# A change to a kernel

A Trainium2 kernel in raw Bass. Each change is traced through the code before it is run; then its result is given, and at the end why.

## The reference

~~~python
import numpy as np
import jax
import jax.numpy as jnp
def _softmax(x, axis=-1):
    return jax.nn.softmax(x, axis=axis)
def _gelu(x):
    return jax.nn.gelu(x, approximate=True)
def _silu(x):
    return jax.nn.silu(x)
def _sigmoid(x):
    return jax.nn.sigmoid(x)
def _layernorm(x, axis=-1, eps=1e-05):
    m = jnp.mean(x, axis=axis, keepdims=True)
    v = jnp.var(x, axis=axis, keepdims=True)
    return (x - m) / jnp.sqrt(v + eps)
def _scatter_add(tgt, idx, src, axis=0):
    return tgt.at[idx].add(src)
def _segment_sum(src, seg, n):
    return jax.ops.segment_sum(src, seg, n)
kernel_name = 'mk_adaln_d1_jaxref_r8_2445a7'
def setup_inputs(seed: int=0):
    np.random.seed(seed)
    _w = jnp.asarray
    def _L0_attn_setup():
        import jax, jax.numpy as jnp
        import numpy as np
        EPS = 1e-15
        HEAD_DIM = 32
        PAD_VAL = 1.0
        key = jax.random.key(seed)
        k1, k2, k3, k4 = jax.random.split(key, 4)
        B, N, C = (2, 512, 256)
        s = 1.0 / np.sqrt(C).astype(np.float32)
        x = jax.random.normal(k1, (B, N, C), jnp.float32)
        w_qkv = jax.random.normal(k2, (3 * C, C), jnp.float32) * s
        w_proj = jax.random.normal(k3, (C, C), jnp.float32) * s
        b_proj = jax.random.normal(k4, (C,), jnp.float32) * 0.01
        return {'x': x, 'w_qkv': w_qkv, 'w_proj': w_proj, 'b_proj': b_proj}
    _L0_attn_in = _L0_attn_setup()
    def _L0_ffn_setup():
        import jax, jax.numpy as jnp
        import numpy as np
        H = 256
        M = 176
        E = 32
        TOPK = 6
        G = 8
        TOPK_G = 4
        SH = 2
        B, S = (1, 128)
        key = jax.random.key(seed)
        ks = jax.random.split(key, 9)
        sc = 0.02
        return {'x': jax.random.normal(ks[0], (B, S, H), dtype=jnp.float32), 'w_router': jax.random.normal(ks[1], (H, E), dtype=jnp.float32) * sc, 'corr_bias': jax.random.normal(ks[2], (E,), dtype=jnp.float32) * 0.1, 'gate_w': jax.random.normal(ks[3], (E, H, M), dtype=jnp.float32) * sc, 'up_w': jax.random.normal(ks[4], (E, H, M), dtype=jnp.float32) * sc, 'down_w': jax.random.normal(ks[5], (E, M, H), dtype=jnp.float32) * sc, 'sh_gate_w': jax.random.normal(ks[6], (H, M * SH), dtype=jnp.float32) * sc, 'sh_up_w': jax.random.normal(ks[7], (H, M * SH), dtype=jnp.float32) * sc, 'sh_down_w': jax.random.normal(ks[8], (M * SH, H), dtype=jnp.float32) * sc}
    _L0_ffn_in = _L0_ffn_setup()
    _L0_c = _w((lambda *s: np.random.randn(*s).astype(np.float32) * 0.05)(2, 256))
    _L0_wmod = _w((lambda *s: np.random.randn(*s).astype(np.float32) * 0.05)(256, 6 * 256) * 256 ** (-0.5))
    _d = {'L0_attn_x': _L0_attn_in['x'], 'L0_attn_w_qkv': _L0_attn_in['w_qkv'], 'L0_attn_w_proj': _L0_attn_in['w_proj'], 'L0_attn_b_proj': _L0_attn_in['b_proj'], 'L0_ffn_w_router': _L0_ffn_in['w_router'], 'L0_ffn_corr_bias': _L0_ffn_in['corr_bias'], 'L0_ffn_gate_w': _L0_ffn_in['gate_w'], 'L0_ffn_up_w': _L0_ffn_in['up_w'], 'L0_ffn_down_w': _L0_ffn_in['down_w'], 'L0_ffn_sh_gate_w': _L0_ffn_in['sh_gate_w'], 'L0_ffn_sh_up_w': _L0_ffn_in['sh_up_w'], 'L0_ffn_sh_down_w': _L0_ffn_in['sh_down_w'], 'L0_c': _L0_c, 'L0_wmod': _L0_wmod}
    _x0 = _d['L0_attn_x']
    _d['L0_attn_x'] = jax.random.normal(jax.random.fold_in(jax.random.key(seed), 1), (2, 1024, 256), dtype=_x0.dtype)
    del _x0
    return _d
def reference(L0_attn_x, L0_attn_w_qkv, L0_attn_w_proj, L0_attn_b_proj, L0_ffn_w_router, L0_ffn_corr_bias, L0_ffn_gate_w, L0_ffn_up_w, L0_ffn_down_w, L0_ffn_sh_gate_w, L0_ffn_sh_up_w, L0_ffn_sh_down_w, L0_c, L0_wmod):
    def _L0_attn_ref(x, w_qkv, w_proj, b_proj):
        import jax, jax.numpy as jnp
        import numpy as np
        EPS = 1e-15
        HEAD_DIM = 32
        PAD_VAL = 1.0
        B, N, C = x.shape
        d = HEAD_DIM
        h = C // d
        qkv = (x @ w_qkv.T).reshape(B, N, 3, C)
        q, k, v = (qkv[:, :, 0], qkv[:, :, 1], qkv[:, :, 2])
        def to_heads(t):
            return t.reshape(B, N, h, d).transpose(0, 2, 3, 1)
        q = jax.nn.relu(to_heads(q))
        k = jax.nn.relu(to_heads(k))
        v = to_heads(v)
        v_pad = jnp.pad(v, ((0, 0), (0, 0), (0, 1), (0, 0)), constant_values=PAD_VAL)
        vk = jnp.einsum('bhen,bhdn->bhed', v_pad, k)
        out = jnp.einsum('bhed,bhdn->bhen', vk, q)
        out = out[:, :, :-1] / (out[:, :, -1:] + EPS)
        out = out.reshape(B, C, N).transpose(0, 2, 1)
        return out @ w_proj.T + b_proj
    def _L0_ffn_ref(x, w_router, corr_bias, gate_w, up_w, down_w, sh_gate_w, sh_up_w, sh_down_w):
        import jax, jax.numpy as jnp
        import numpy as np
        H = 256
        M = 176
        E = 32
        TOPK = 6
        G = 8
        TOPK_G = 4
        SH = 2
        B, S = (1, 128)
        b, s, h = x.shape
        xf = x.reshape(-1, h)
        T = xf.shape[0]
        logits = xf @ w_router
        scores = jax.nn.sigmoid(logits)
        sfc = scores + corr_bias
        grp = sfc.reshape(T, G, E // G)
        top2, _ = jax.lax.top_k(grp, 2)
        group_scores = top2.sum(-1)
        _, gidx = jax.lax.top_k(group_scores, TOPK_G)
        group_mask = jax.nn.one_hot(gidx, G, dtype=jnp.float32).sum(axis=1) > 0
        score_mask = jnp.repeat(group_mask, E // G, axis=1)
        masked = jnp.where(score_mask, sfc, -jnp.inf)
        _, topk_idx = jax.lax.top_k(masked, TOPK)
        topk_w = jnp.take_along_axis(scores, topk_idx, axis=1)
        combine = jnp.zeros((T, E), dtype=x.dtype).at[jnp.arange(T)[:, None], topk_idx].add(topk_w)
        g = jnp.einsum('th,ehm->etm', xf, gate_w)
        u = jnp.einsum('th,ehm->etm', xf, up_w)
        eo = jnp.einsum('etm,emh->eth', jax.nn.silu(g) * u, down_w)
        routed = jnp.einsum('te,eth->th', combine, eo)
        shared = jax.nn.silu(xf @ sh_gate_w) * (xf @ sh_up_w) @ sh_down_w
        return (routed + shared).reshape(b, s, h)
    x = L0_attn_x
    mod = (_silu(L0_c) @ L0_wmod).reshape(L0_c.shape[0], 6, 1, -1)
    sa, ca, ga, sb, cb, gb = (mod[:, 0], mod[:, 1], mod[:, 2], mod[:, 3], mod[:, 4], mod[:, 5])
    ga = (2 * (ga >= 0) - 1) * jnp.maximum(jnp.abs(ga), 0.25)
    gb = (2 * (gb >= 0) - 1) * jnp.maximum(jnp.abs(gb), 0.25)
    h = _layernorm(x, axis=-1) * (1 + ca) + sa
    x = x + ga * _L0_attn_ref(h, L0_attn_w_qkv, L0_attn_w_proj, L0_attn_b_proj)
    h = _layernorm(x, axis=-1) * (1 + cb) + sb
    x = x + gb * _L0_ffn_ref(h, L0_ffn_w_router, L0_ffn_corr_bias, L0_ffn_gate_w, L0_ffn_up_w, L0_ffn_down_w, L0_ffn_sh_gate_w, L0_ffn_sh_up_w, L0_ffn_sh_down_w)
    return x
_drawn_inputs = setup_inputs
def setup_inputs(seed=0):
    import zlib
    import numpy as np
    out = dict(_drawn_inputs(seed))
    spreads = {}
    factors = {'L0_attn_w_qkv': 4.927,
     'L0_attn_w_proj': 4.499,
     'L0_attn_b_proj': 8.0,
     'L0_ffn_w_router': 8.0,
     'L0_ffn_corr_bias': 8.0,
     'L0_ffn_gate_w': 8.0,
     'L0_ffn_up_w': 8.0,
     'L0_ffn_down_w': 8.0,
     'L0_ffn_sh_gate_w': 8.0,
     'L0_ffn_sh_up_w': 8.0,
     'L0_ffn_sh_down_w': 8.0,
     'L0_c': 3.778,
     'L0_wmod': 3.798}
    for name, (base, spread) in spreads.items():
        noise = np.random.default_rng([zlib.crc32(name.encode()), seed]).standard_normal(out[name].shape)
        drawn = base * np.exp(spread * noise) if base else spread * noise
        out[name] = jnp.asarray(drawn.astype(out[name].dtype))
    for name, factor in factors.items():
        out[name] = (out[name] * factor).astype(out[name].dtype)
    return out
~~~

## The kernel

This version passes the check below. Parts that the changes do not touch are left out, as marked.

~~~python
def build_block(nc, x_in, w_qkv, w_proj, b_proj, w_router, corr_bias, gate_w, up_w, down_w,
                sh_gate_w, sh_up_w, sh_down_w, cond, w_mod, out):
# ... lines 3 to 9 stand in the diff
    T = B * N
    NT = T // P
    TB = NT // B
    GT = 4
    NG = TB // GT
    W = GT * P
    KC = C // P
# ... lines 17 to 20 left out
    E, _, M = gate_w.shape
    M2 = 2 * M
    KD = M // 2
    SM = sh_gate_w.shape[1]
    SC = [(a, min(P, SM - a)) for a in range(0, SM, P)]
    TOPK, G, TOPG = 6, 8, 4
# ... lines 27 to 29 left out
    FEWEST = T * TOPK // P // 4 - 1
    MAP_W = P + 8
    XW = C + 2 * E
    REC = E + 1
    PAIR_ROWS = T * E
# ... lines 35 to 39 left out
    with ctx:
        def sb(name, shape, dt=f32):
            return ctx.enter_context(nc.sbuf_tensor(name, shape, dt))
        def sem(name):
            return ctx.enter_context(nc.semaphore(name))
# ... lines 45 to 52 left out
        pair_rows = nc.dram_tensor("pair_rows", (PAIR_ROWS, XW), f32).ap()
# ... lines 54 to 63 left out
        XH = sb("XH", [P, NT, XW])
        X = XH[:, :, 0:C]
# ... lines 66 to 68 left out
        h2T = tok_buf[:, :].rearrange("p (b k n) -> p b k n", b=B, k=KC)
# ... lines 70 to 77 left out
        rows_i = sb("rows_i", [P, NT, TOPK], i32)
        ident = sb("ident", [P, P])
# ... lines 80 to 84 left out
        rstd2 = sb("rstd2", [P, NT])
        minus_half = sb("minus_half", [P, TB])
        modT = sb("modT", [P, 4, B])
        mapf = sb("mapf", [P, 5])
        block = sb("block", [P, 3])
        part = shared_part(down, 2 * E * C)
        wmod_sb = part(KC * 6 * C).rearrange("p (k n) -> p k n", k=KC)
        csT = part(KC * B).rearrange("p (k b) -> p k b", k=KC)
        csB = part(KC * B * P).rearrange("p (k b n) -> p k b n", k=KC, b=B)
# ... lines 94 to 96 left out
        wpT = part(B * KC * C).rearrange("p (b k o) -> p b k o", b=B, k=KC)
        gate_rows = part(B * C)
        gb = gate_rows.rearrange("p (b c) -> p b c", b=B)
        rows = part(B * 4 * C).rearrange("p (b r c) -> p b r c", b=B, r=4)
        bga = part(B * C).rearrange("p (b c) -> p b c", b=B)
# ... lines 102 to 109 left out
        c_row = oT[0:B, 0].rearrange("p k n -> p (k n)")
        part = shared_part(gate_up[:, EARLY * KC * M2:], (E - EARLY) * KC * M2)
# ... lines 112 to 117 left out
        ones_bf = part(P // 2).bitcast(bf16)
        weighed = part(GT * TOPK * E).rearrange("p (i k e) -> p i k e", i=GT, k=TOPK)
        more = part(E * NT).rearrange("p (e n) -> p e n", e=E)
# ... lines 121 to 126 stand in the diff
        before = part(GT * E).rearrange("p (e i) -> p e i", i=GT)
        pair = part(4 * GT * G).rearrange("p (a m h) -> p a m h", a=2, h=2)
        gs = part(TB * G).rearrange("p (i g) -> p i g", i=TB)
        gmask = part(TB * G).rearrange("p (i g) -> p i g", i=TB)
        top = part(TB * 8).rearrange("p (i k) -> p i k", i=TB)
        top_f = part(TB * 8).rearrange("p (i k) -> p i k", i=TB)
# ... lines 133 to 139 stand in the diff
        yw = part(R * C).rearrange("p (s c) -> p s c", s=R)
        act_g = part(2 * M).rearrange("p (s m) -> p s m", s=2)
        act = part(2 * M).rearrange("p (s m) -> p s m", s=2)
        rec = part(R * REC).rearrange("p (s w) -> p s w", s=R)
        pair_weight = part(R)
        map_i = down[96:97, 0:2 * MAP_W + 1].bitcast(i32)
        assert KD <= 96
        gb_again = gate_up[:, 2 * NT * C:2 * NT * C + B * C].rearrange("p (b c) -> p b c", b=B)
        sums = gate_up[:, 0:2 * NT * C].rearrange("p (a i c) -> p a i c", a=2, i=NT)
        banks = [ctx.enter_context(nc.psum_tensor(f"bank{i}", [P, 512], f32)) for i in range(8)]
        filled = [sem(f"bank{i}_filled") for i in range(8)]
        drained = [sem(f"bank{i}_drained") for i in range(8)]
        ld_c, ld_mod, ld_qkv, ld_proj, ld_route, ld_sh = (sem("ld_" + n) for n in ("c", "mod", "qkv", "proj", "route", "shared"))
        ld_mod_rows = sem("ld_mod_rows")
        ld_x = [sem(f"ld_x{i}") for i in range(NT // GT)]
        ld_early, ld_late = sem("ld_early_weights"), sem("ld_late_weights")
        consts, ident_ready = sem("constants_ready"), sem("identity_ready")
        pool_passed = sem("pool_passed_waits")
        dve_own, pool_own = sem("dve_own_steps"), sem("pool_own_steps")
# ... lines 159 to 165 stand in the diff
        zeros_ready, sums_clear, heads_clear = sem("zeros_ready"), sem("token_sums_clear"), sem("segment_heads_clear")
        dest_ready = sem("destinations_ready")
        sh_stored = [sem(f"shared_rows_stored{s}") for s in range(2)]
        mapf_ready = sem("map_columns_ready")
        gb_ready, gb_stored, gb_back = sem("gate_rows_ready"), sem("gate_rows_stored"), sem("gate_rows_back")
        rec_loaded = [sem(f"block_records_loaded{s}") for s in range(R)]
# ... lines 172 to 179 stand in the diff
        pool_added, out_ready, stored = sem("gpsimd_sums_added"), sem("out_ready"), sem("out_stored")
        use = {}
        uses = [0] * 8
# ... lines 183 to 271 left out
        def of(key):
            return banks[use[key][0]]
# ... lines 274 to 286 left out
        def await_computed(eng, key):
            eng.wait_ge(full(key), use[key][1])
        def await_read(eng, key):
            eng.wait_ge(free(key), use[key][1])
        def wait(eng, s, value):
            if not isinstance(value, int) or value > 0:
                eng.wait_ge(s, value)
# ... lines 294 to 303 left out
        def blocks(eng, step):
# ... lines 305 to 308 left out
            with eng.Fori(0, (TURNS - FEWEST) // 2) as two:
                turn = two * 2 + FEWEST
# ... lines 311 to 318 left out
        def _(sp):
# ... lines 320 to 323 left out
            sp.dma_start(X[:, 0:GT, :], x_v[:, 0, 0:GT, :]).then_inc(ld_x[0], 16)
            sp.dma_start(X[:, GT:2 * GT, :], x_v[:, 0, GT:2 * GT, :]).then_inc(ld_x[1], 16)
# ... lines 326 to 328 left out
            for g in range(2, NT // GT):
                sp.dma_start(X[:, g * GT:(g + 1) * GT, :], x_v[:, g // NG, g % NG * GT:(g % NG + 1) * GT, :]).then_inc(ld_x[g], 16)
# ... lines 331 to 334 left out
            for m, (a, n) in enumerate(SC):
# ... lines 336 to 346 left out
            sp.dma_start(pair_rows.rearrange("(r e) w -> r e w", e=E)[0:P],
                         zeros[:, :].unsqueeze(1).broadcast_to([P, E, XW])).then_inc(heads_clear, 16)
            sp.wait_ge(gb_ready, B)
            sp.dma_start(gb_dram, gate_rows[0:1, :]).then_inc(gb_stored, 16)
            for b in range(B):
                for g in range(NG):
                    for i in range(GT - 2, GT):
                        await_read(sp, ("proj", b, g * GT + i))
                    t = b * TB + g * GT
                    sp.dma_start(x1_tiles[:, b, g * GT:(g + 1) * GT, :], X[:, t:t + GT, :]).then_inc(x1_stored[t // GT], 16)
            sp.wait_ge(h2_ready, NT)
# ... lines 358 to 362 left out
            sp.wait_ge(recs_ready, 2 * B)
            sp.wait_ge(mapf_ready, 1)
            load_gate_up(EARLY, E, ld_late)
# ... lines 366 to 372 stand in the diff
            for c in range(R):
                load_rows(c, cols[c])
            def step(turn, last):
                cols = load_values(sp, SP, 1, turn, 0)
# ... lines 377 to 385 stand in the diff
                            sp.wait_ge(dest_ready, n + 2 - R)
                        load_records((c + 1) % R, cols[c + 1])
                if isinstance(turn, int) and turn == 0:
                    for g in range(NT // GT):
                        t = g * GT
                        sp.dma_start(X[:, t:t + GT, :], x1_tiles[:, t // TB, t % TB:t % TB + GT, :]).then_inc(x1_back, 16)
# ... lines 392 to 406 left out
            for g in range(NT // OT):
                t = g * OT
                sp.wait_ge(out_ready, g + 1)
                sp.dma_start(out_v[:, t // TB, t % TB:t % TB + OT, :], X[:, t:t + OT, :]).then_inc(stored, 16)
            sp.wait_ge(stored, 16 * NT // OT)
        @program.gpsimd
        def _(pool):
# ... lines 414 to 419 left out
            link(nc.gpsimd.memset(ident[:, :], 0.0))
            nc.gpsimd.affine_select(out=ident[:, :], in_=ident[:, :], compare_op=ALU.not_equal, fill=1.0,
# ... lines 422 to 439 left out
            link(nc.gpsimd.memset(XH[:, :, C + E:XW], 0.0))
            for b in range(B):
                last = nc.gpsimd.iota(XH[:, b * TB:(b + 1) * TB, C + E:C + E + 1].bitcast(i32), [[1, TB]],
# ... lines 443 to 453 left out
            for t in range(NT):
                pool.wait_ge(xn_ready, t + 1)
                nc.gpsimd.tensor_tensor(X[:, t, :], X[:, t, :], bga[:, t // TB, :], ALU.add).then_inc(xb_ready, 1)
            def second_deviation(b, g):
                a = b * TB + g * GT
                pool.wait_ge(var2_ready, a + GT)
                power(rstd2[:, a:a + GT], mv2[:, a:a + GT, 1], GT).then_inc(rstd2_ready, 1)
            def dispatch(a, z):
# ... lines 462 to 470 stand in the diff
            dispatch(0, 25)
            second_deviation(1, 0)
# ... lines 473 to 478 left out
            def scatter(c, n, turns):
                pool.wait_ge(y_scaled, n + 1)
                pool.wait_ge(dest_ready, n + 1)
                wait(pool, scattered[(c - 2) % R], 16 * turns)
                pool.sem_inc(pool_passed, 1)
                nc.gpsimd.indirect_dma_start(
                    out=token_sums[c % 2], out_offset=bass.IndirectOffsetOnAxis(ap=dest[:, c:c + 1], axis=0),
                    in_=yw[:, c, :], in_offset=None, bounds_check=T - 1, oob_is_err=False,
                    compute_op=ALU.add).then_inc(scattered[c], 16)
            def step(turn, last):
                for c in range(R):
                    n = R * turn + c
                    if not first(n):
                        scatter((c - 1) % R, n - 1, turn + (c == R - 1))
                    if last and c == R - 1:
                        scatter(c, n, turn + 1)
# ... lines 495 to 500 left out
        def _(act_e):
            ps = await_result(act_e, ("c",))
            nc.scalar.activation(csT, ps[:, 0:KC * B].rearrange("p (k b) -> p k b", k=KC),
                                 ACT.Silu).then_inc(free(("c",)), 1)
            for g in range(2 * KC):
                key = ("wT", g)
                ps = await_result(act_e, key)
                n = 3 * C // 2
                nc.scalar.activation(wT[:, g // 2, (g % 2) * n:(g % 2 + 1) * n], ps[:, 0:n], ACT.Copy).then_inc(free(key), 1)
            def tokens(b, g):
                for k in range(KC):
                    key = ("hT", b, g, k)
                    ps = await_result(act_e, key)
                    if b == 0 and g == 0 and k == 0:
                        await_read(act_e, ("modT",))
                    nc.scalar.activation(hT[:, k, :], ps[:, :], ACT.Identity, bias=modT[:, k, b:b + 1],
                                         scale=modT[:, KC + k, b:b + 1]).then_inc(free(key), 1)
            def queries(b, g, k):
                key = ("q", b, g, k)
                ps = await_result(act_e, key)
                if b >= 1:
                    await_computed(act_e, ("o", b - 1, (g + 1) * GT - 1))
# ... lines 523 to 527 left out
            def tile(b, i):
                t = b * TB + i
                key = ("kv", b, i)
                ps = await_result(act_e, key)
                if t >= 2:
                    if (t - 2) % TB == TB - 1:
                        await_computed(act_e, ("vk", (t - 2) // TB, KC - 1))
                    else:
                        act_e.wait_ge(kv_used, t - 1 - (t - 2) // TB)
                if t == 0:
                    act_e.wait_ge(consts, 4)
                nc.scalar.activation(kk[:, t % 2, :], ps[:, 0:C], ACT.Relu)
                nc.scalar.activation(vv[:, t % 2, :, 0:HD], ps[:, C:2 * C].rearrange("p (h e) -> p h e", h=NH),
                                     ACT.Copy).then_inc(free(key), 1)
# ... lines 542 to 544 left out
            def attend(b):
                for i in range(TB):
                    key = ("oT", b, i)
                    ps = await_result(act_e, key)
                    if i >= 2:
                        await_computed(act_e, ("proj", b, i - 2))
                    nc.scalar.activation(oT[:, i % 2], ps[:, 0:C].rearrange("p (k n) -> p k n", k=KC),
                                         ACT.Copy).then_inc(free(key), 1)
# ... lines 553 to 563 left out
            def turned(b, g):
                for k in range(KC):
                    key = ("h2T", b, g, k)
                    ps = await_result(act_e, key)
                    nc.scalar.activation(h2T[:, b, k, g * W:(g + 1) * W], ps[:, :], ACT.Copy).then_inc(free(key), 1)
            def scores(b, g):
                key = ("router", b, g)
                ps = await_result(act_e, key)
# ... lines 572 to 577 stand in the diff
                    ps = await_result(act_e, key)
                    if (b, g) != (0, 0) and m == 0:
                        await_computed(act_e, ("sd", b, g * GT - 1) if g else ("sd", b - 1, TB - 1))
                    nc.scalar.activation(sT[0:n, m, :], ps[0:n, :], ACT.Silu).then_inc(free(key), 1)
            def shared_rows(b, g):
                for i in range(g * GT, (g + 1) * GT):
                    t = b * TB + i
                    key = ("sd", b, i)
                    ps = await_result(act_e, key)
                    if t == 0:
                        act_e.wait_ge(sums_clear, 16)
                        act_e.wait_ge(heads_clear, 16)
                    wait(act_e, sh_stored[t % 2], 16 * (t // 2))
                    nc.scalar.activation(sh_rows[:, t % 2, :], ps[:, 0:C], ACT.Copy).then_inc(free(key), 1)
                    await_read(act_e, key)
                    act_e.dma_start(sums_v[0][:, b, i, :], sh_rows[:, t % 2, :]).then_inc(sh_stored[t % 2], 16)
            head(0, 0)
            tiles(0, 0)
            head(0, 1)
            tiles(0, 1)
            attend(0)
# ... lines 599 to 608 stand in the diff
            attend(1)
# ... lines 610 to 619 stand in the diff
            for g in range(NG):
                hidden(1, g)
                shared_rows(1, g)
            def silu(c, n):
                act_e.wait_ge(gu_done, n + 1)
                if not isinstance(n, int) or n >= 2:
                    act_e.wait_ge(act_done, n - 1)
                nc.scalar.activation(act_g[:, c % 2, :], banks[1 + c % 2][:, 0:M], ACT.Silu).then_inc(silu_done, 1)
            def copy_act(c, n):
                act_e.wait_ge(act_turned, n + 1)
                wait(act_e, y_done, n - 1)
                nc.scalar.activation(aT[0:KD, c % 2, :, :], banks[3][0:KD, 0:2 * P].rearrange("p (m n) -> p m n", m=2),
                                     ACT.Copy).then_inc(aT_copied, 1)
            def weigh(c, n):
                act_e.wait_ge(y_done, n + 1)
                act_e.wait_ge(weight_ready, n + 1)
                if not isinstance(n, int) or n >= R:
                    act_e.wait_ge(pool_passed, n - 1)
                nc.scalar.activation(yw[:, c, :], banks[4 + c % 2][:, 0:C], ACT.Copy,
                                     scale=pair_weight[:, c:c + 1]).then_inc(y_scaled, 1)
            await_read(act_e, ("map",))
            silu(0, 0)
            def step(turn, last):
                for c in range(R):
                    n = R * turn + c
# ... lines 645 to 651 left out
            blocks(act_e, step)
        @program.vector
        def _(dve):
# ... lines 655 to 665 left out
            def link_free(ins, key):
                ins.then_inc(free(key), 1)
                await_read(dve, key)
# ... lines 669 to 682 left out
            await_read(dve, ("c",))
            V.tensor_copy(csB, csT.unsqueeze(3).broadcast_to([P, KC, B, P])).then_inc(cs_ready, 1)
# ... lines 685 to 729 left out
            def tile_step(b, i):
# ... lines 731 to 735 left out
                if rows_here:
# ... lines 737 to 740 left out
                    V.tensor_tensor(X[:, t, :], ps[:, 0:C], X[:, t, :], ALU.add).then_inc(free(rows_key), 1)
# ... lines 742 to 744 left out
                if rows_here:
                    await_read(dve, rows_key)
                    statistics = mark(V.bn_stats(stats[:, t, :], X[:, t, :]))
                if heads_here:
                    after(inverse)
                    if i >= 2:
                        await_computed(dve, ("oT", b, i - 2))
                    V.tensor_tensor(o[:, i % 2, :].rearrange("p (h e) -> p h e", h=NH), heads[:, :, 0:HD],
                                    rden[:, i % 2, :].unsqueeze(2).broadcast_to([P, NH, HD]), ALU.mult).then_inc(free(heads_key), 1)
                if rows_here:
                    after(statistics)
                    V.bn_aggr(mv2[:, t, :], stats[:, t, :]).then_inc(var2_ready, 1)
            def second_norm(b, g):
                dve.wait_ge(rstd2_ready, b * NG + g + 1)
                dve.wait_ge(var2_ready, b * TB + (g + 1) * GT)
                dve.wait_ge(x1_stored[b * NG + g], 16)
                for i in range(g * GT, (g + 1) * GT):
                    t = b * TB + i
# ... lines 763 to 771 stand in the diff
            def choose(b, g):
                half = slice(g * GT, (g + 1) * GT)
                t = b * TB + g * GT
                shape = [P, GT, E]
                await_read(dve, ("router", b, g))
# ... lines 777 to 803 left out
                else:
                    await_computed(dve, ("ranks", 0, g))
# ... lines 806 to 815 left out
                dve.wait_ge(sel_ready, b * NG + g + 1)
# ... lines 817 to 829 left out
            def list_rows(b, g):
# ... lines 831 to 835 left out
                V.tensor_copy(rows_i[:, t:t + GT, :], top_f[:, half, 0:TOPK]).then_inc(recs_ready, 1)
# ... lines 837 to 839 left out
            def hidden(b, g):
                for m, (a, n) in enumerate(SC):
                    key = ("su", b, g, m)
                    ps = await_result(dve, key)
                    await_read(dve, ("sg", b, g, m))
# ... lines 845 to 862 left out
            link(V.tensor_reduce(seg[:, 0, :], more, AX.X, ALU.add))
# ... lines 864 to 867 left out
            link(V.tensor_reduce(mapf[:, 0:1], seg[:, 2, :], AX.X, ALU.add))
# ... lines 869 to 871 left out
            link(V.tensor_reduce(block[:, 0:1], seg[:, 0, :], AX.X, ALU.add))
            link(V.tensor_tensor(seg[:, 3, :], seg[:, 3, :], used[:, :], ALU.mult))
            link(V.tensor_reduce(block[:, 1:2], seg[:, 3, :], AX.X, ALU.add))
# ... lines 875 to 883 left out
            link(V.tensor_reduce(mapf[:, 2:3], seg[:, 3, 0:TURNS], AX.X, ALU.add))
# ... lines 885 to 887 left out
            await_computed(dve, ("map",))
# ... lines 889 to 894 left out
            link(V.scalar_tensor_tensor(out=own_expert, in0=own_expert, scalar=-float(2 * T), in1=ps[:, 0:P],
                                        op0=ALU.mult, op1=ALU.add))
            V.tensor_copy(map_i[0:1, 0:2 * MAP_W].rearrange("p (a n) -> p a n", a=2)[:, :, 1:P + 1],
# ... lines 898 to 908 stand in the diff
                    dve.wait_ge(act_turned, n - 1)
                V.tensor_tensor(act[:, c % 2, :], act_g[:, c % 2, :], banks[1 + c % 2][:, M:M2], ALU.mult).then_inc(act_done, 1)
            def pick_weight(c, turn, n):
                dve.wait_ge(rec_loaded[c], 16 * turn + 16)
                V.scalar_tensor_tensor(out=rec[:, c, 0:E], in0=iota_e[:, :], scalar=own_expert[:, bass.ds(n, 1)], in1=rec[:, c, 0:E],
                                       op0=ALU.is_equal, op1=ALU.mult,
                                       accum_out=pair_weight[:, c:c + 1]).then_inc(weight_ready, 1)
            def bound_tokens(c, n):
                if not isinstance(n, int) or n >= R:
                    dve.wait_ge(pool_passed, n - 1)
# ... lines 919 to 931 stand in the diff
                        bound_tokens((c - 1) % R, n - 1)
                    pick_weight(c, turn, n)
# ... lines 934 to 938 left out
            for g in range(NT // OT):
# ... lines 940 to 947 left out
                V.tensor_tensor(X[:, rows_g, :], X[:, rows_g, :], total, ALU.add).then_inc(out_ready, 1)
        @program.tensor
        def _(pe):
            mm = nc.tensor.matmul
            def turn(out_ap, in_ap):
                return nc.tensor.transpose(out_ap, in_ap, ident[:, :])
# ... lines 954 to 956 left out
            for k in range(KC):
                last = nc.tensor.transpose(ps[:, k * B:(k + 1) * B], c_row[:, k * P:(k + 1) * P], ident[0:B, 0:B])
            last.then_inc(full(("c",)), 1)
            pe.wait_ge(ld_qkv, 16)
            for g in range(2 * KC):
                ps = fill(pe, ("wT", g))
                for o3 in range(3):
                    last = turn(ps[:, o3 * P:(o3 + 1) * P], wqkv_raw[:, (g % 2) * 3 + o3, (g // 2) * P:(g // 2 + 1) * P])
                last.then_inc(full(("wT", g)), 1)
            pe.wait_ge(ld_mod, 16)
            await_read(pe, ("c",))
# ... lines 968 to 990 left out
            def drained_by(key):
                await_read(pe, key)
            def outer(b, i):
                t = b * TB + i
                drained_by(("kv", b, i))
                for k in range(KC):
                    if i == 0:
                        wait(pe, drained[6 + k], use[("vk", b, k)][1] - 1)
# ... lines 999 to 1004 left out
            def tokens(b, g):
                keys = [("hT", b, g, k) for k in range(KC)]
                for k in range(KC):
                    fill(pe, keys[k])
                for i in range(GT):
                    t = b * TB + g * GT + i
                    pe.wait_ge(xn_ready, t + 1)
                    for k in range(KC):
                        last = turn(of(keys[k])[:, i * P:(i + 1) * P], xn[:, t, k * P:(k + 1) * P])
                        if i == GT - 1:
                            last.then_inc(full(keys[k]), 1)
# ... lines 1016 to 1043 left out
            def attend(b):
                for k in range(KC):
                    drained_by(("vk", b, k))
                drained_by(("q", b, NG - 1, KC - 1))
                for i in range(TB + 2):
# ... lines 1049 to 1055 left out
                    if 1 <= i <= TB:
# ... lines 1057 to 1059 left out
                        for k in range(KC):
                            last = turn(ps[:, k * P:(k + 1) * P], o[:, (i - 1) % 2, k * P:(k + 1) * P])
# ... lines 1062 to 1080 left out
            def turn_h2(b, g):
                keys = [("h2T", b, g, k) for k in range(KC)]
                for k in range(KC):
                    fill(pe, keys[k])
# ... lines 1085 to 1091 stand in the diff
                key = ("router", b, g)
                fill(pe, key)
                if b == 0 and g == 0:
                    pe.wait_ge(ld_route, 32)
                for k in range(KC):
                    drained_by(("h2T", b, g, k))
                for i in range(GT):
                    a = (g * GT + i) * P
                    for k in range(KC):
                        last = mm(of(key)[:, i * E:(i + 1) * E], h2T[:, b, k, a:a + P], router[:, k, :],
                                  start=k == 0, stop=k == KC - 1)
                last.then_inc(full(key), 1)
            def ranks(b, g):
                pe.wait_ge(sel_ready, b * NG + g + 1)
# ... lines 1106 to 1115 left out
            def hidden(b, g):
                if b == 0 and g == 0:
                    pe.wait_ge(ld_sh, 16 * (2 + len(SC)))
                for m, (a, n) in enumerate(SC):
                    for s, name in enumerate(("sg", "su")):
                        key = (name, b, g, m)
                        ps = fill(pe, key)
                        for k in range(KC):
                            last = mm(ps[0:n, :], sh_gu[:, s, k, a:a + n], h2T[:, b, k, g * W:(g + 1) * W],
                                      start=k == 0, stop=k == KC - 1)
                        last.then_inc(full(key), 1)
            def shared_rows(b, g):
                for i in range(GT):
                    key = ("sd", b, g * GT + i)
                    ps = fill(pe, key)
                    for m, (a, n) in enumerate(SC):
                        if i == 0:
                            drained_by(("su", b, g, m))
# ... lines 1134 to 1176 left out
            mm(ps[:, 0:P], mapf[:, 0:1].broadcast_to([P, P]), ident[:, :], start=True, stop=True)
            mm(ps[0:1, P:2 * P], mapf[:, 1:2], ident[:, :], start=True, stop=True)
            for a in range(2):
                last = mm(ps[:, (2 + a) * P:(3 + a) * P], mapf[:, 3 + a:4 + a].broadcast_to([P, P]), ident[:, :],
# ... lines 1181 to 1183 left out
            hidden(1, 1)
            shared_rows(1, 1)
            for bank in range(8):
# ... lines 1187 to 1200 stand in the diff
                last.then_inc(gu_done, 1)
            def turn_act(c, n):
                pe.wait_ge(act_done, n + 1)
                wait(pe, aT_copied, n)
                for m in range(2):
                    last = nc.tensor.transpose(banks[3][0:KD, m * P:(m + 1) * P], act[:, c % 2, m * KD:(m + 1) * KD], ident[:, :])
                last.then_inc(act_turned, 1)
            def down_rows(c, n, e):
                pe.wait_ge(aT_copied, n + 1)
                wait(pe, y_scaled, n - 1)
                for m in range(2):
                    last = mm(banks[4 + c % 2][:, 0:C], aT[0:KD, c % 2, m, :],
                              down[0:KD, bass.ds(e * C + m * E * C, C)], start=m == 0, stop=m == 1)
                last.then_inc(y_done, 1)
# ... lines 1215 to 1229 stand in the diff
                    if not last or c + 2 < R:
                        gate_and_up(c, n + 2, experts[c + 3])
                    if last and c == R - 1:
# ... lines 1233 to 1237 left out
def kernel(**inputs):
# ... lines 1239 to 1249 left out
    args.append(nc.dram_tensor("out_0", shape, _mybir.dt.float32, kind="ExternalOutput").ap())
# ... lines 1251 to 1253 left out
~~~

## The check

Each version is built for the chip and then run in the instruction-level simulator with its race detector on. The run must end, and the outputs must be finite and agree with the reference within bounds. A version can fail by a data race, a semaphore race, a deadlock, NaN or inf, wrong values, a read of memory that it has not written, or a refusal by the build. The simulator fills memory that was never written with NaN and refuses most reads of bytes that still belong to an earlier tile.

## Change 1, to the kernel above

~~~diff
--- before.py
+++ after.py
@@ -3,7 +3,7 @@
     import concourse.bass as bass
     from concourse import mybir
     from contextlib import ExitStack
-    f32, i32, u32, bf16 = mybir.dt.float32, mybir.dt.int32, mybir.dt.uint32, mybir.dt.bfloat16
+    f32, i32, u32, bf16, u16 = mybir.dt.float32, mybir.dt.int32, mybir.dt.uint32, mybir.dt.bfloat16, mybir.dt.uint16
     ALU, ACT, AX = mybir.AluOpType, mybir.ActivationFunctionType, mybir.AxisListType
     P = 128
     B, N, C = x_in.shape
@@ -121,6 +121,7 @@
         seg = part(4 * E).rearrange("p (a e) -> p a e", a=4)
         iota_n = part(NT)
         bias_bc = part(E)
+        h2 = part(GT * C).rearrange("p (i c) -> p i c", i=GT)
         stats = part(NT * 6).rearrange("p (i k) -> p i k", i=NT)
         mv = part(NT * 2).rearrange("p (i k) -> p i k", i=NT)
         mv2 = part(NT * 2).rearrange("p (i k) -> p i k", i=NT)
@@ -133,7 +134,7 @@
         top_i = part(TB * 8).bitcast(u32).rearrange("p (i k) -> p i k", i=TB)
         part = shared_part(tok_buf, NT * C // 2)
         R = 4
-        xg = part(R * C).rearrange("p (s c) -> p s c", s=R)
+        x_halves = part(R * C).bitcast(u16).rearrange("p (s q n) -> p s q n", s=R, q=2 * KC)
         xT = part(2 * C).rearrange("p (s k n) -> p s k n", s=2, k=KC)
         aT = part(2 * 2 * P).rearrange("p (s m n) -> p s m n", s=2, m=2)
         part = shared_part(tok_buf[:, NT * C // 2:], NT * C // 2)
@@ -159,7 +160,8 @@
         var_ready, rstd_ready, xn_ready, xb_ready = (sem(n) for n in ("var_ready", "rstd_ready", "xn_ready", "xb_ready"))
         cs_ready, wpT_ready, kv_used = (
             sem(n) for n in ("csB_ready", "gated_projection_ready", "keys_values_used"))
-        var2_ready, rstd2_ready, h2_ready = (sem(n) for n in ("var2_ready", "rstd2_ready", "h2_ready"))
+        var2_ready, rstd2_ready, h2_ready, split_ready = (
+            sem(n) for n in ("var2_ready", "rstd2_ready", "h2_ready", "halves_ready"))
         x1_stored = [sem(f"x1_stored{g}") for g in range(NT // GT)]
         x1_back = sem("x1_back")
         sel_ready, recs_ready, dispatched = (sem(n) for n in ("chosen_ready", "rows_ready", "rows_dispatched"))
@@ -172,8 +174,8 @@
         x_loaded = [sem(f"block_rows_loaded{s}") for s in range(R)]
         weight_ready = sem("pair_weight_ready")
         scattered = [sem(f"scattered{s}") for s in range(R)]
-        x_turned, xT_copied, gu_done, silu_done, act_done, act_turned, aT_copied, y_done, y_scaled = (
-            sem(n) for n in ("x_turned", "xT_copied", "gate_up_done", "silu_done", "act_done", "act_turned", "aT_copied", "y_done", "y_scaled"))
+        xT_joined, gu_done, silu_done, act_done, act_turned, aT_copied, y_done, y_scaled = (
+            sem(n) for n in ("xT_joined", "gate_up_done", "silu_done", "act_done", "act_turned", "aT_copied", "y_done", "y_scaled"))
         OT = 2
         POOL_ADDS = (1, 3, 5, 6)
         fetched = [sem(f"sums_fetched{g}") for g in range(NT // OT)]
@@ -366,7 +368,7 @@
             await_read(sp, ("map",))
             sp.wait_ge(dispatched, 16 * NT * TOPK)
             def load_rows(c, col):
-                sp.dma_start(xg[:, c, :], pair_rows[bass.DynSlice(col, P, E), 0:C]).then_inc(x_loaded[c], 16)
+                sp.dma_start_transpose(x_halves[:, c], pair_rows[bass.DynSlice(col, P, E), 0:C].bitcast(u16)).then_inc(x_loaded[c], 16)
             def load_records(c, col):
                 sp.dma_start(rec[:, c, :], pair_rows[bass.DynSlice(col, P, E), C:C + REC]).then_inc(rec_loaded[c], 16)
             cols = load_values(sp, SP, 1, 0, 0)
@@ -377,9 +379,10 @@
                 for c in range(R):
                     n = R * turn + c
                     if not last:
-                        sp.wait_ge(x_turned, n + 1)
+                        sp.wait_ge(xT_joined, n + 1)
                         load_rows(c, cols[c + R])
                     if first(n):
+                        await_read(sp, ("su", B - 1, NG - 1, len(SC) - 1))
                         load_records(c, cols[c])
                     if not last or c + 1 < R:
                         if not isinstance(n, int) or n + 1 >= R:
@@ -462,9 +465,10 @@
                 for n in range(a, z):
                     t, k = n // TOPK, n % TOPK
                     pool.wait_ge(recs_ready, t // GT + 1)
+                    pool.wait_ge(split_ready, (t // GT + 1) * GT)
                     nc.gpsimd.indirect_dma_start(
-                        out=pair_rows, out_offset=bass.IndirectOffsetOnAxis(ap=rows_i[:, t, k:k + 1], axis=0),
-                        in_=XH[:, t, :], in_offset=None).then_inc(dispatched, 16)
+                        out=pair_rows.bitcast(i32), out_offset=bass.IndirectOffsetOnAxis(ap=rows_i[:, t, k:k + 1], axis=0),
+                        in_=XH[:, t, :].bitcast(i32), in_offset=None).then_inc(dispatched, 16)
             second_deviation(0, 0)
             second_deviation(0, 1)
             pool.wait_ge(heads_clear, 16)
@@ -572,6 +576,13 @@
                 t = b * TB + g * GT
                 nc.scalar.activation(score_cols[:, t:t + GT, :], ps[:, 0:GT * E].rearrange("p (i e) -> p i e", i=GT),
                                      ACT.Sigmoid).then_inc(free(key), 1)
+            def split(b, g):
+                for i in range(GT):
+                    t = b * TB + g * GT + i
+                    act_e.wait_ge(h2_ready, t + 1)
+                    nc.scalar.activation(X[:, t, :].bitcast(u16).rearrange("p (h c) -> p h c", h=2),
+                                         h2[:, i, :].bitcast(u16).rearrange("p (c h) -> p h c", h=2),
+                                         ACT.Copy).then_inc(split_ready, 1)
             def hidden(b, g):
                 for m, (a, n) in enumerate(SC):
                     key = ("sg", b, g, m)
@@ -599,10 +610,12 @@
             load_sigmoid()
             turned(0, 0)
             scores(0, 0)
+            split(0, 0)
             for i in range(GT - 1):
                 tile(1, i)
             turned(0, 1)
             scores(0, 1)
+            split(0, 1)
             tile(1, GT - 1)
             head(1, 1)
             tiles(1, 1)
@@ -610,10 +623,12 @@
             load_sigmoid()
             turned(1, 0)
             scores(1, 0)
+            split(1, 0)
             hidden(0, 0)
             load_sigmoid()
             turned(1, 1)
             scores(1, 1)
+            split(1, 1)
             shared_rows(0, 0)
             hidden(0, 1)
             shared_rows(0, 1)
@@ -763,9 +778,13 @@
                     last = V.scalar_tensor_tensor(out=X[:, t, :], in0=X[:, t, :], scalar=mv2[:, t, 0:1],
                                                   in1=rows[:, b, 2, :], op0=ALU.subtract, op1=ALU.mult)
                 link(last)
+                if b or g:
+                    dve.wait_ge(split_ready, b * TB + g * GT)
+                    for k in range(KC):
+                        await_computed(dve, ("h2T", b, 0, k) if g else ("h2T", b - 1, NG - 1, k))
                 for i in range(g * GT, (g + 1) * GT):
                     t = b * TB + i
-                    V.scalar_tensor_tensor(out=X[:, t, :], in0=X[:, t, :], scalar=rstd2[:, t:t + 1],
+                    V.scalar_tensor_tensor(out=h2[:, i % GT, :], in0=X[:, t, :], scalar=rstd2[:, t:t + 1],
                                            in1=rows[:, b, 1, :], op0=ALU.mult, op1=ALU.add).then_inc(h2_ready, 1)
             def over(ap, shape, axis):
                 return ap.unsqueeze(axis).broadcast_to(shape)
@@ -898,11 +917,12 @@
                           ps[0:1, 0:2 * P].rearrange("p (a n) -> p a n", a=2)).then_inc(free(("map",)), 1)
             await_read(dve, ("map",))
             hidden(1, 1)
-            def copy_x(c, n):
-                dve.wait_ge(x_turned, n + 1)
+            def join_x(s, c, n, turn):
+                dve.wait_ge(x_loaded[s], 16 * (turn + 1))
                 if not isinstance(n, int) or n >= 2:
                     dve.wait_ge(gu_done, n - 1)
-                V.tensor_copy(xT[:, c % 2], banks[0][:, 0:C].rearrange("p (k n) -> p k n", k=KC)).then_inc(xT_copied, 1)
+                V.tensor_copy(xT[:, c % 2].bitcast(u16).rearrange("p k (n h) -> p h k n", h=2),
+                              x_halves[:, s].rearrange("p (h k) n -> p h k n", h=2)).then_inc(xT_joined, 1)
             def multiply(c, n):
                 dve.wait_ge(silu_done, n + 1)
                 if not isinstance(n, int) or n >= 2:
@@ -919,13 +939,13 @@
                 V.scalar_tensor_tensor(out=dest[:, c:c + 1], in0=own_expert[:, bass.ds(n, 1)], scalar=-1.0,
                                        in1=rec[:, c, E:E + 1].bitcast(i32), op0=ALU.mult, op1=ALU.max).then_inc(dest_ready, 1)
             for c in range(2):
-                copy_x(c, c)
+                join_x(c, c, c, 0)
             multiply(0, 0)
             def step(turn, last):
                 for c in range(R):
                     n = R * turn + c
                     if not last or c + 2 < R:
-                        copy_x(c, n + 2)
+                        join_x((c + 2) % R, c, n + 2, turn + (c + 2) // R)
                     if not last or c + 1 < R:
                         multiply(c + 1, n + 1)
                     if not first(n):
@@ -1085,7 +1105,7 @@
                 for i in range(GT):
                     pe.wait_ge(h2_ready, b * TB + g * GT + i + 1)
                     for k in range(KC):
-                        last = turn(of(keys[k])[:, i * P:(i + 1) * P], X[:, b * TB + g * GT + i, k * P:(k + 1) * P])
+                        last = turn(of(keys[k])[:, i * P:(i + 1) * P], h2[:, i, k * P:(k + 1) * P])
                         if i == GT - 1:
                             last.then_inc(full(keys[k]), 1)
             def route(b, g):
@@ -1187,14 +1207,8 @@
                 pe.wait_ge(drained[bank], uses[bank])
             pe.wait_ge(ld_early, 16 * EARLY // 8 * 2 * KC)
             pe.wait_ge(ld_late, 16 * (2 + 2 * KC))
-            def turn_x(s, n, turn):
-                pe.wait_ge(x_loaded[s], 16 * (turn + 1))
-                wait(pe, xT_copied, n)
-                for k in range(KC):
-                    last = nc.tensor.transpose(banks[0][:, k * P:(k + 1) * P], xg[:, s, k * P:(k + 1) * P], ident[:, :])
-                last.then_inc(x_turned, 1)
             def gate_and_up(c, n, e):
-                pe.wait_ge(xT_copied, n + 1)
+                pe.wait_ge(xT_joined, n + 1)
                 for k in range(KC):
                     last = mm(banks[1 + c % 2][:, 0:M2], xT[:, c % 2, k, :],
                               gate_up[:, bass.ds(e * (KC * M2) + k * M2, M2)], start=k == 0, stop=k == KC - 1)
@@ -1215,15 +1229,11 @@
             PE = mybir.EngineType.PE
             experts = load_values(pe, PE, 0, 0, 0)
             for c in range(2):
-                turn_x(c, c, 0)
-            for c in range(2):
                 gate_and_up(c, c, experts[c])
             def step(turn, last):
                 experts = load_values(pe, PE, 0, turn, -1)
                 for c in range(R):
                     n = R * turn + c
-                    if not last or c + 2 < R:
-                        turn_x((c + 2) % R, n + 2, turn + (c + 2) // R)
                     turn_act(c, n)
                     if not first(n):
                         down_rows((c - 1) % R, n - 1, experts[c])
~~~

### Trace

1. The hunks, in order.
   - `u16` is added.
   - `h2 = part(GT * C)` takes 1024 words per partition of the late part of `gate_up`.
   - `xg` becomes `x_halves` [P,4,4,128] u16, the same 1024 words.
   - Semaphores: `split_ready` and `xT_joined` are new; `x_turned` and `xT_copied` go.
   - SP: `load_rows` becomes a DMA transpose; its slot wait becomes `xT_joined`; a wait on the last `su` bank is added before the first records.
   - GpSimd: `dispatch` waits for `split_ready` and moves i32 views.
   - ScalarE: `split(b, g)` runs after each `scores`.
   - VectorE: `second_norm` writes `h2`; `join_x` replaces `copy_x`.
   - TensorE: `turn_h2` reads `h2`; `turn_x` is deleted.

2. Data format. `split` reads `h2` as "(c h)" and writes "(h c)", so the row becomes 256 low halves and then 256 high halves. The Trainium skill's ScalarE page gives fp32 internal compute. A u16 is at most 65535, so Copy with unit scale and zero bias is exact. The row is 512 u16 = 1024 bytes = C fp32 words, leaving columns C and above untouched.

3. Transpose shape. The source is 128 rows of 512 u16, and the result is 512 x 128, held as q = 0..3 blocks of 128 partitions. Thus q=0,1 are low halves of channel chunks 0,1 and q=2,3 are high halves. `join_x` reads "(h k)" and writes `xT` through "(n h)", with h=0 at the even u16. For h=1, k=1, source q=3 goes to chunk 1's odd u16. Bits of every word are rejoined in the order `split` parted them. `join_x` copies u16 to u16, and every u16 is below 2^24, so the copy is exact.

4. Legality. The skill's DMA page asks a transpose for HWDGE, an SBUF destination, a 2-byte dtype, partitions in multiples of 16 and 32-byte alignment. SP issues it, u16 is 2 bytes, there are 128 rows, and each slot is 1024 bytes. Only SP issues transposes in the printed lines, so the two-stream corruption condition is absent. How the builder treats `DynSlice` followed by `bitcast` is not shown. The indirect DMA casts neither side: both are i32.

5. `h2` reuse. Group (0,1) waits `split_ready >= 4` and both `("h2T", 0, 0, k)` banks computed; (1,0) waits 8 and group (0,1)'s banks; (1,1) waits 12 and group (1,0)'s. These cover both readers, ScalarE and TensorE, before slots 0..3 are overwritten. `i % GT` is 0..3 and matches `h2[:, i, :]` in both readers.

6. X overwrite. `split` for tile t waits `h2_ready >= t + 1`, signalled by the instruction that reads X and writes `h2`. The x1 store has completed earlier through `x1_stored`. Dispatch of tile 5 waits `split_ready >= 8`; tile 15 waits 16. Later `x1_back` writes X after SP's `dispatched` wait, which covers every scatter and therefore every split.

7. Does the new waiting close a cycle? ScalarE runs `scores(0,0)`, `split(0,0)`, three tiles, `turned(0,1)`. `second_norm(0,1)` needs 4 splits, all earlier than `turned(0,1)`. `dispatch(0,25)` reaches n=24, t=4, needing `recs_ready` 2 and split 8; `split(0,1)` directly follows `scores(0,1)`, which the second record already implies. GpSimd then does `second_deviation(1,0)`, and `split(0,1)` needs none of it. `second_norm(1,1)` needs 12, with `split(1,0)` ahead of `hidden(0,0)` and `turned(1,1)`. No printed cycle appears; the exact TensorE and VectorE call order is left out.

8. Main loop. The initial joins are n=0,1. At step n, `join_x` handles n+2 and waits `gu_done >= n + 1`, so the same-parity `xT` reader is finished. TensorE waits `xT_joined >= n + 3` for that block. Slot numbers: turn 0, c=2 joins slot 0 for turn 1 and waits `x_loaded[0] >= 32`. SP loads that slot at n=0 after `xT_joined >= 1`. The last turn stops at c+2 < R on both sides. Each load semaphore has at most one outstanding load per slot.

9. Waits lost with `turn_x`. TensorE formerly drained all banks before `x_turned`, which also protected `h2T` when records and `xT` arrived. `x_halves`, `xT` and `aT` lie in the b=0 half. Could `join_x` write `xT` while TensorE still reads `h2T`? VectorE's `hidden(1, 1)` precedes it, and that takes the last `su` result, after TensorE's earlier reads. Records lie in the b=1 half: SP's new `await_read` on ("su", 1, 1, last) follows TensorE's last `hidden(1,1)` matmul. First `load_rows` writes only b=0 bytes, still behind the `map` wait as the old loads were. `act_g` waits `gu_done`, behind TensorE's full drain.

10. Late weights over `h2`. SP waits `recs_ready >= 4` and `mapf_ready >= 1`, then `load_gate_up(EARLY, E, ld_late)`. Records of (1,1) imply the router result, hence TensorE's `h2` reads. Is `split(1,1)` finished? It follows `scores(1,1)`, so the router result alone does not order it. ScalarE's `hidden(0,1)` follows that split in a FIFO queue, and VectorE's `hidden` waits for the `sg` read. Only `hidden(1, 1)` is printed after the map arithmetic; if `hidden(0,1)` or `hidden(1,0)` precede `mapf_ready` on VectorE, the split is ordered before the load. Those calls are among lines 845 to 894, left out. The printed tail suggests this order, but does not prove it.

11. Space: the lines giving `EARLY` and the first parts of that region are omitted, so no total can be formed. `h2` adds 4 KiB per partition inside an existing buffer; `x_halves` is size-neutral.

12. Weighing. Format, slots, counts and the waits removed with `turn_x` all close. The riskiest access is `split(1,1)` reading `h2` against the late weight load; its closure runs through `mapf_ready` and VectorE's earlier shared-hidden work. A possible race there ranks first among residual risks, with builder acceptance of the dynamic transpose and the region's capacity next. No certain fault emerges, so the forecast is a pass.

Verdict before the run: it passes the check (chance of passing: 70 in 100).

### Result

The version passed the check. It also gave the right result on a Trainium2 chip.

## Why change 1 passed

A near version produced NaN or inf:

~~~text
NonfiniteError: bank0 has 53 nan elements, 0.1617431640625%
~~~

From that version to this one (the hunks that bear on the fault; 13 others are left out):

~~~diff
--- before.py
+++ after.py
@@ -134,5 +135,5 @@
         part = shared_part(tok_buf, NT * C // 2)
         R = 4
-        xg = part(R * C).rearrange("p (s c) -> p s c", s=R)
+        x_halves = part(R * C).bitcast(u16).rearrange("p (s q n) -> p s q n", s=R, q=2 * KC)
         xT = part(2 * C).rearrange("p (s k n) -> p s k n", s=2, k=KC)
         aT = part(2 * 2 * P).rearrange("p (s m n) -> p s m n", s=2, m=2)
@@ -367,5 +369,5 @@
             sp.wait_ge(dispatched, 16 * NT * TOPK)
             def load_rows(c, col):
-                sp.dma_start_transpose(xg[:, c, :].bitcast(mybir.dt.uint16).rearrange("p (q n) -> p q n", q=4), pair_rows[bass.DynSlice(col, P, E), 0:C].bitcast(mybir.dt.uint16)).then_inc(x_loaded[c], 16)
+                sp.dma_start_transpose(x_halves[:, c], pair_rows[bass.DynSlice(col, P, E), 0:C].bitcast(u16)).then_inc(x_loaded[c], 16)
             def load_records(c, col):
                 sp.dma_start(rec[:, c, :], pair_rows[bass.DynSlice(col, P, E), C:C + REC]).then_inc(rec_loaded[c], 16)
@@ -463,7 +466,8 @@
                     t, k = n // TOPK, n % TOPK
                     pool.wait_ge(recs_ready, t // GT + 1)
+                    pool.wait_ge(split_ready, (t // GT + 1) * GT)
                     nc.gpsimd.indirect_dma_start(
-                        out=pair_rows, out_offset=bass.IndirectOffsetOnAxis(ap=rows_i[:, t, k:k + 1], axis=0),
-                        in_=XH[:, t, :], in_offset=None).then_inc(dispatched, 16)
+                        out=pair_rows.bitcast(i32), out_offset=bass.IndirectOffsetOnAxis(ap=rows_i[:, t, k:k + 1], axis=0),
+                        in_=XH[:, t, :].bitcast(i32), in_offset=None).then_inc(dispatched, 16)
             second_deviation(0, 0)
             second_deviation(0, 1)
@@ -573,4 +577,11 @@
                 nc.scalar.activation(score_cols[:, t:t + GT, :], ps[:, 0:GT * E].rearrange("p (i e) -> p i e", i=GT),
                                      ACT.Sigmoid).then_inc(free(key), 1)
+            def split(b, g):
+                for i in range(GT):
+                    t = b * TB + g * GT + i
+                    act_e.wait_ge(h2_ready, t + 1)
+                    nc.scalar.activation(X[:, t, :].bitcast(u16).rearrange("p (h c) -> p h c", h=2),
+                                         h2[:, i, :].bitcast(u16).rearrange("p (c h) -> p h c", h=2),
+                                         ACT.Copy).then_inc(split_ready, 1)
             def hidden(b, g):
                 for m, (a, n) in enumerate(SC):
@@ -899,9 +918,10 @@
             await_read(dve, ("map",))
             hidden(1, 1)
-            def copy_x(c, n):
-                dve.wait_ge(x_turned, n + 1)
+            def join_x(s, c, n, turn):
+                dve.wait_ge(x_loaded[s], 16 * (turn + 1))
                 if not isinstance(n, int) or n >= 2:
                     dve.wait_ge(gu_done, n - 1)
-                V.tensor_copy(xT[:, c % 2], banks[0][:, 0:C].rearrange("p (k n) -> p k n", k=KC)).then_inc(xT_copied, 1)
+                V.tensor_copy(xT[:, c % 2].bitcast(u16).rearrange("p k (n h) -> p h k n", h=2),
+                              x_halves[:, s].rearrange("p (h k) n -> p h k n", h=2)).then_inc(xT_joined, 1)
             def multiply(c, n):
                 dve.wait_ge(silu_done, n + 1)
@@ -1188,12 +1208,6 @@
             pe.wait_ge(ld_early, 16 * EARLY // 8 * 2 * KC)
             pe.wait_ge(ld_late, 16 * (2 + 2 * KC))
-            def turn_x(s, n, turn):
-                pe.wait_ge(x_loaded[s], 16 * (turn + 1))
-                wait(pe, xT_copied, n)
-                for k in range(KC):
-                    last = nc.tensor.transpose(banks[0][:, k * P:(k + 1) * P], xg[:, s, k * P:(k + 1) * P], ident[:, :])
-                last.then_inc(x_turned, 1)
             def gate_and_up(c, n, e):
-                pe.wait_ge(xT_copied, n + 1)
+                pe.wait_ge(xT_joined, n + 1)
                 for k in range(KC):
                     last = mm(banks[1 + c % 2][:, 0:M2], xT[:, c % 2, k, :],
~~~

The easiest break was the data format. The X-bar moves 2-byte elements (DMA page), while a row holds 4-byte words. `split` first parts a row into 256 low and 256 high halves. `join_x` then reads `x_halves` and writes `xT` through "(n h)", pairing q=0 with q=2 and q=1 with q=3. Both copies move u16 values up to 65535, exact in the fp32 datapath.

The near version transposed the same rows as u16 without parting them, and `turn_x` read `xg` as fp32. Each word then held the same half of one channel for two adjacent rows. On even partitions these were two low halves, so the exponent bits were mantissa noise. `turn_x` wrote 128 x 256 = 32768 words of `banks[0]`, and 53/32768 is exactly the printed 0.1617431640625%. If low halves are uniform, 16384 such words give about 64 with an all-ones exponent, close to 53. The message names only bank0, so `turn_x` is the likely writer.

The deciding rule, that halves must be rejoined before a word is read as fp32, comes from the code with the DMA page's 2-byte limit. Removing `turn_x` and adding `split` and `join_x` meets it. The scatter's i32 views also keep parted words from being handled as fp32; a version without them is not run.

The trace in hindsight. The forecast was right. Steps 2 and 3 decided it: bits parted by `split` return to their own words in `join_x`, the point at which the near version failed. Recounted: dispatch of t=4 waits `split_ready` 8; group (1,1) waits 12; `x_halves`, `xT` and `aT` take 1024 + 512 + 512 = 2048 words, exactly the b=0 half of `h2T`. Step 10 rested on left-out lines for `split(1,1)` against the late weights, step 11 on the unseen `EARLY`, step 4 on the builder's handling of `DynSlice` with `bitcast`. The pass settles the last two, and the race detector reported nothing for step 10. Step 4 noted that i32 avoids a cast but did not name the NaN-shaped words it carries.

To carry over. When fp32 data goes through a 2-byte DMA transpose, trace one word's two halves through the transpose and check that they are rejoined before any instruction reads the bytes as fp32.
